# Causal multi-head attention followed by a top-two mixture-of-experts layer

A Trainium2 kernel in raw Bass, and a series of changes to it. Each change is traced through the code, then its result is given.

A first block normalises the eight batches, transposes them, computes gate logits and prepares the routing data, with `xin` and `xt` double-buffered. The second block walks 32 units, one per batch and head group, each of 12 steps in which the tensor engine forms scores, the scalar engine takes exponentials and the tensor engine multiplies by the values. Units of batches 2 to 4 also run expert pairs, and units of batches 5 to 7 combine expert outputs. For each unit a norm bound sets `flag`: when it is set, the tensor and vector engines find row maxima through the PSUM bank `m0` and copy them to `maxrow`, and otherwise `maxrow` is zeroed. Each engine runs its own instruction stream, and counted semaphores such as `slow_pe`, `slow_dve` and `maxready` order them.

## The inputs

The reference program's inputs, by name, type and shape:

~~~text
L0_attn_x: float32 [8, 1024, 256]
L0_attn_Wq: float32 [256, 256]
L0_attn_Wk: float32 [256, 256]
L0_attn_Wv: float32 [256, 256]
L0_attn_Wo: float32 [256, 256]
L0_ffn_gate_w: float32 [16, 256]
L0_ffn_expert_w: float32 [16, 256, 256]
L0_ffn_expert_b: float32 [16, 256]
~~~

## The kernel

This version passes the check below. Parts that the changes do not touch are left out, as marked.

~~~python
from contextlib import ExitStack
import numpy as np
import concourse.bass as bass
from concourse import mybir
F32 = mybir.dt.float32
BF16 = mybir.dt.bfloat16
I32 = mybir.dt.int32
ALU = mybir.AluOpType
ACT = mybir.ActivationFunctionType
X = mybir.AxisListType.X
ds = bass.ds
P = 128
B, S, D = 8, 1024, 256
H, DK = 16, 16
G = 4
HG = H // G
GD = HG * DK
C = D // P
TB = S // P
T = B * TB
N = B * S
E = 16
MT = 2 * N // P + E
PAIRS = MT // 2
PU = 6
B_MOE, B_COMB = 2, 5
B_LAST = B - 1
CU = 4
assert (B_COMB - B_MOE) * G * PU == PAIRS
HALF = S // 2
SCALE = DK ** -0.5
SAFE = 60.0
NORM2 = SAFE / SCALE
BIG = -3.0e38
EPS = 1e-5
STEPS = [(1, j) for j in range(8)] + [(0, j) for j in range(4)]
NS = len(STEPS)
EX = 2 * NS
MK = NS - 4
SLOTS_Q = [0, 0, 0, 1, 1, 2]
SLOTS_K = [0, 1, 2, 0, 1, 0]
CREDIT = 2
MASK0 = S - P
MASKW = MASK0 + S
SLOW = TB * HG * 2
SLOW_PE = SLOW + 1
SLOW_DVE = 2 * SLOW + 6
NLOAD = 7
def first_q(k):
    hf, j = STEPS[k]
    return max(HALF * hf, P * j)
def width(k):
    return HALF * (STEPS[k][0] + 1) - first_q(k)
def is_diag(k):
    hf, j = STEPS[k]
    return j * P >= HALF * hf
def wait(eng, sem, value):
    if isinstance(value, int) and value <= 0:
        return
    eng.wait_ge(sem, value)
def wait_apart(eng, sem, value, tick):
    eng.wait_ge(sem, value)
    eng.sem_inc(tick, 1)
def build(nc, a):
    xnt_d = nc.dram_tensor("xnt_scratch", [B, P, C, S], F32, kind="Internal").ap()
    xn_d = nc.dram_tensor("xn_scratch", [N, D], F32, kind="Internal").ap()
    h_d = nc.dram_tensor("h_scratch", [N, D], F32, kind="Internal").ap()
    y_d = nc.dram_tensor("y_scratch", [MT * P, D], F32, kind="Internal").ap()
    list_d = nc.dram_tensor("list_scratch", [P * MT, 1], I32, kind="Internal").ap()
    part_d = [nc.dram_tensor(f"part_scratch{i}", [3, 2, DK, HG * S], BF16, kind="Internal").ap() for i in range(2)]
    max_d = [nc.dram_tensor(f"max_scratch{i}", [3, HG, TB, P], BF16, kind="Internal").ap() for i in range(2)]
    x_rows = a["x"].rearrange("b s d -> (b s) d")
    out_rows = a["out"].rearrange("b s d -> (b s) d")
    with ExitStack() as ctx:
        def sb(name, shape, dt=F32, to=ctx):
            return to.enter_context(nc.sbuf_tensor(name, shape, dt))
        def sem(name):
            return ctx.enter_context(nc.semaphore(name))
# ... lines 79 to 91 left out
        zero_i = sb("zero_i", [P, MT], I32)
        masks = sb("masks", [P, MASKW], BF16)
        s_const = sem("s_const")
        s_made = sem("s_made")
        s_tick = sem("s_tick")
        with ExitStack() as p1:
            def sb1(name, shape, dt=F32):
                return sb(name, shape, dt, p1)
            def ps1(name, shape, dt=F32):
                return p1.enter_context(nc.psum_tensor(name, shape, dt))
            gate = sb1("gate", [P, C, E])
            xin = [sb1(f"xin{i}", [P, TB, D]) for i in range(2)]
            xt = [sb1(f"xt_out{i}", [P, C, S]) for i in range(2)]
            stat = sb1("stat", [P, TB, 6])
            mv = sb1("mv", [P, TB, 2])
# ... lines 107 to 153 left out
            with nc.Block() as block:
                @block.sync
                def _(sp):
                    sp.dma_start(xin[0][:], a["x"][0].rearrange("(t p) d -> p t d", p=P)).then_inc(s_x[0], 16)
                    sp.dma_start(xin[1][:], a["x"][1].rearrange("(t p) d -> p t d", p=P)).then_inc(s_x[1], 16)
                    sp.dma_start(ident[:], a["ident"]).then_inc(s_const, 16)
                    sp.dma_start(constf[:], a["upper"]).then_inc(s_const, 16)
                    sp.dma_start(gate[:], a["gate_wT"].rearrange("(c p) e -> p c e", p=P)).then_inc(s_const, 16)
                    sp.dma_start(iota_e[:], a["iota_e"]).then_inc(s_const, 16)
                    sp.dma_start(iota_m[:], a["iota_m"]).then_inc(s_const, 16)
                    sp.dma_start(work[0][:, 0, 0:2 * HG], a["headsum"]).then_inc(s_const, 16)
                    sp.dma_start(wv[:], a["Wv"].rearrange("(c p) n -> p c n", p=P)).then_inc(s_const, 16)
                    sp.dma_start(wo[:], a["Wo"].rearrange("(c p) n -> p c n", p=P)).then_inc(s_const, 16)
                    sp.dma_start(wqk[:], a["Wqk"]).then_inc(s_const, 16)
                    sp.dma_start(cosT[:], a["cosT"]).then_inc(s_const, 16)
                    sp.dma_start(sinT[:], a["sinT"]).then_inc(s_const, 16)
                    sp.dma_start(xt[1][:].rearrange("p c s -> p (c s)")[:, 0:MASKW], a["masks"]).then_inc(s_const, 16)
                    sp.wait_ge(s_zero, 1)
                    sp.dma_start(list_d.rearrange("(p m) o -> p (m o)", p=P), zero_i[:]).then_inc(s_list0, 16)
                    def turn_over(i, more):
                        for par in range(2):
                            n = 2 * i + par
                            wait_apart(sp, s_ln, n + 1, s_tick)
                            sp.dma_start(xn_d[ds(n * S, S)].rearrange("(t p) d -> p t d", p=P), xin[par][:]).then_inc(s_xn_st[par], 16)
                            wait_apart(sp, s_xt, n * 4 + 4, s_tick)
                            sp.dma_start(xnt_d[ds(n, 1)].rearrange("o p c s -> p (o c) s"), xt[par][:]).then_inc(s_xt_st[par], 16)
                            if more:
                                wait_apart(sp, s_xn_st[par], 16 * (i + 1), s_tick)
                                sp.dma_start(xin[par][:], a["x"][ds(n + 2, 1)].rearrange("o (t p) d -> p (o t) d", p=P)).then_inc(s_x[par], 16)
                    with sp.Fori(0, B // 2 - 1) as i:
                        turn_over(i, True)
                    turn_over(B // 2 - 1, False)
                    for par in range(2):
                        sp.wait_ge(s_xn_st[par], 16 * (B // 2))
                        sp.wait_ge(s_xt_st[par], 16 * (B // 2))
                    sp.wait_ge(s_const, 16 * 12)
                    sp.wait_ge(s_list0, 16)
                @block.gpsimd
                def _(pool):
                    pool.memset(zero_i[:], 0).then_inc(s_zero, 1)
                    pool.iota(token[:], pattern=[[P, T]], base=0, channel_multiplier=1)
                    pool.memset(ones_b[:], 1.0)
                    pool.memset(onesT[:], 1.0)
                    pool.memset(ones_e[:], 1.0).then_inc(s_made, 1)
                @block.vector
                def _(dve):
                    dve.wait_ge(s_const, 16 * 12)
                    dve.wait_ge(s_made, 1)
                    dve.tensor_copy(identb[:], ident[:])
                    dve.tensor_copy(upper_b[:], constf[:])
                    dve.tensor_copy(masks[:], xt[1][:].rearrange("p c s -> p (c s)")[:, 0:MASKW])
                    dve.tensor_copy(headsum[:], work[0][:, 0, 0:2 * HG]).then_inc(s_made, 1)
                    with dve.Fori(0, B // 2) as i:
                        for par in range(2):
                            n = 2 * i + par
                            dve.wait_ge(s_x[par], 16 * (i + 1))
                            for t in range(TB):
                                last = dve.bn_stats(stat[:, t, :], xin[par][:, t, :])
                            last.then_inc(s_var, 1)
                            wait_apart(dve, s_var, 3 * n + 1, s_tick)
                            for t in range(TB):
                                last = dve.bn_aggr(mv[:, t, :], stat[:, t, :])
                            last.then_inc(s_var, 1)
                            dve.wait_ge(s_var, 3 * n + 2)
                            dve.tensor_scalar(vareps[:], mv[:, :, 1], EPS, None, ALU.add).then_inc(s_var, 1)
                            dve.wait_ge(s_std, n + 1)
                            dve.reciprocal(rstd[:], std[:]).then_inc(s_lgc, 1)
                            dve.wait_ge(s_lgc, 2 * n + 1)
                            for t in range(TB):
                                last = dve.tensor_scalar(xin[par][:, t, :], xin[par][:, t, :], mv[:, t, 0:1],
                                                         rstd[:, t:t + 1], ALU.subtract, ALU.mult)
                            last.then_inc(s_ln, 1)
                            dve.wait_ge(s_lg, n + 1)
                            dve.tensor_copy(logit[:, ds(n * TB, TB), :], lg[:]).then_inc(s_lgc, 1)
                    step = [0]
                    def then(ins):
                        step[0] += 1
                        ins.then_inc(s_r, 1)
                        dve.wait_ge(s_r, step[0])
                    def over_e(v):
                        return v.unsqueeze(2).broadcast_to([P, T, E])
# ... lines 235 to 286 left out
                N_HOT, N_SUB = 12, 14
                @block.tensor
                def _(pe):
                    pe.wait_ge(s_const, 16 * 12)
                    with pe.Fori(0, B // 2) as i:
                        for par in range(2):
                            n = 2 * i + par
                            pe.wait_ge(s_ln, n + 1)
                            for q in range(4):
                                pe.wait_ge(s_xt, 4 * n)
                                for t in range(2):
                                    for c in range(C):
                                        last = pe.transpose(turn[q][:, 2 * t + c, :], xin[par][:, 2 * q + t, c * P:(c + 1) * P], ident[:])
                                last.then_inc(s_turn, 1)
                            pe.wait_ge(s_xt, 4 * n + 4)
                            pe.wait_ge(s_lgc, 2 * n)
                            for t in range(TB):
                                for c in range(C):
                                    last = pe.matmul(lg[:, t, :], xt[par][:, c, t * P:(t + 1) * P], gate[:, c, :], start=(c == 0), stop=(c == C - 1))
                            last.then_inc(s_lg, 1)
                    pe.wait_ge(s_r, N_HOT)
                    for hh in range(2):
                        rhs = hotb[:, hh * T // 2:(hh + 1) * T // 2, :]
                        pe.matmul(rank[:, hh], upper_b[:], rhs, start=True, stop=True)
                        last = pe.matmul(turn[2 + hh][:].rearrange("p a b -> p (a b)"), ones_b[:], rhs, start=True, stop=True)
                    last.then_inc(s_rpe, 1)
                @block.scalar
                def _(act):
                    def copy_out(i, first):
                        for par in range(2):
                            n = 2 * i + par
                            act.wait_ge(s_var, 3 * n + 3)
                            act.activation(std[:], vareps[:], ACT.Sqrt).then_inc(s_std, 1)
                            if not first:
                                act.wait_ge(s_xt_st[par], 16 * i)
                                act.wait_ge(s_lg, n - 1)
                            for q in range(4):
                                act.wait_ge(s_turn, 4 * n + q + 1)
                                act.activation(xt[par][:].rearrange("p c (t s) -> p t c s", s=P)[:, 2 * q:2 * q + 2],
                                               turn[q][:].rearrange("p (t c) s -> p t c s", c=C), ACT.Copy).then_inc(s_xt, 1)
                    copy_out(0, True)
                    with act.Fori(1, B // 2) as i:
                        copy_out(i, False)
                    act.wait_ge(s_r, N_SUB)
                    act.activation(work[2][:], work[2][:], ACT.Exp).then_inc(s_ract, 1)
                    act.activation(pick[:], pick[:], ACT.Exp).then_inc(s_ract, 1)
# ... lines 333 to 364 left out
        def ps(name, shape, dt=F32):
            return ctx.enter_context(nc.psum_tensor(name, shape, dt))
# ... lines 367 to 371 left out
        names = ("xT_in xT_used qk_full qk_used rot_mul rot split sq v_full v_used n_full n_used nt_full "
                 "nt_used st exp pmask pv o_copied o_full o_inv o_used e_full e_used w_full w_used "
                 "flagged maxready slow_pe slow_dve ones scattered listed ew_in "
                 "mt_full mt_used mm_full mm_used y_bias y_relu picked pick_c_made h_c1 combined zeroed part_out max_out").split()
        s_ = {n: sem("s_" + n) for n in names}
# ... lines 377 to 384 left out
        def kind(b):
            return "plain" if b < B_MOE else "moe" if b < B_COMB else "comb"
        def walk(eng, unit):
            for b in range(B_MOE):
                for g in range(G):
                    unit(b, g, "plain")
            with eng.Fori(B_MOE, B_COMB) as b:
                for g in range(G):
                    unit(b, g, "moe")
            with eng.Fori(B_COMB, B_LAST) as b:
                for g in range(G):
                    unit(b, g, "comb")
            for g in range(G):
                unit(B_LAST, g, "comb")
        def has_prev(b, g):
            return not (isinstance(b, int) and b == 0 and g == 0)
        def has_prev_batch(b):
            return not (isinstance(b, int) and b == 0)
        def has_next(b, g):
            return not (isinstance(b, int) and b == B_LAST and g == G - 1)
        def pair0(b, g):
            return G * PU * (b - B_MOE) + PU * g
        def round0(b, g, ring):
            return G * PU // ring * (b - B_MOE) + PU // ring * g
        def tile_c0(b, g):
            return G * CU * (b - B_COMB) + CU * g
        def crounds(b, g):
            return G * CU // 2 * (b - B_COMB) + CU // 2 * g
        with nc.Block() as block:
            @block.tensor
            def _(pe):
                def take(sems):
                    for name, value in sems:
                        wait(pe, s_[name], value)
                def project_qk(n, gn, hf, bn):
                    if gn == 0 and hf == 0:
                        wait(pe, s_["xT_in"], 16 * (bn + 1))
                    bank = (m0, m1)[hf]
                    for c in range(C):
                        last = pe.matmul(bank[:], wqk[:, gn, c, :], xT[:, c, hf * HALF:(hf + 1) * HALF], start=(c == 0), stop=(c == C - 1))
                    last.then_inc(s_["qk_full"], 1)
                def project_v(n, gn):
                    for t in range(TB):
                        for c in range(C):
                            last = pe.matmul(m2[:, t * GD:(t + 1) * GD], xT[:, c, t * P:(t + 1) * P], wv[:, c, gn * GD:(gn + 1) * GD],
                                             start=(c == 0), stop=(c == C - 1))
                    last.then_inc(s_["v_full"], 1)
                def norms(n):
                    wait(pe, s_["sq"], n + 1)
                    for t in range(TB):
                        last = pe.matmul(m2[:, t * 2 * HG:(t + 1) * 2 * HG], squares[:, t * P:(t + 1) * P], headsum[:], start=True, stop=True)
                    last.then_inc(s_["n_full"], 1)
                def norm_turn(n):
                    wait(pe, s_["n_used"], n + 1)
                    pe.transpose(m0[0:1, 0:P], nmax[:], ident[:]).then_inc(s_["nt_full"], 1)
                def find_max(n, sl, rnd):
                    wait_apart(pe, s_["flagged"], n + 1, s_tick)
                    v = pe.value_load(flag[0:1, 0:1], min_val=0, max_val=1)
                    with pe.If(v > 0):
                        wait_apart(pe, s_load[sl], 16 * (NLOAD * rnd + 6), s_tick)
                        with pe.Fori(0, TB) as i:
                            for w in range(2 * HG):
                                h, half = w // 2, w % 2
                                pe.wait_ge(s_["slow_dve"], CREDIT + SLOW_DVE * n + 2 * (2 * HG * i + w))
                                pe.matmul(m0[:], q_op[sl][0:96, h, ds(i * P, P)], k_op[sl][0:96, h, half * HALF:(half + 1) * HALF],
                                          start=True, stop=True).then_inc(s_["slow_pe"], 1)
                        pe.wait_ge(s_["slow_dve"], CREDIT + SLOW_DVE * (n + 1))
                        for r in range(3):
                            last = pe.matmul(m0[0:HG * TB, r * P:(r + 1) * P], rmb[:, r, :], identb[:], start=True, stop=True)
                        last.then_inc(s_["slow_pe"], 1)
                    with pe.Else():
                        pe.sem_inc(s_["slow_pe"], SLOW_PE)
                def scores(u, g, k, pr):
                    hf, j = STEPS[k]
                    sl = g % 2
                    wait(pe, s_["exp"], EX * u + 2 * k + pr - 1)
                    for hh in range(2):
                        h = 2 * pr + hh
                        last = pe.matmul(st_ps[pr][:, hh, 0:width(k)], k_op[sl][0:99, h, j * P:(j + 1) * P],
                                         q_op[sl][0:99, h, first_q(k):first_q(k) + width(k)], start=True, stop=True)
                    last.then_inc(s_["st"], 1)
                def values(u, g, k):
                    hf, j = STEPS[k]
                    sl = g % 2
                    first, final = j == 0, k in (7, 11)
                    if first:
                        wait(pe, s_["o_copied"], 2 * u + (1 - hf))
                        if k == 0:
                            wait(pe, s_["v_used"], u + 1)
                    if is_diag(k):
                        wait(pe, s_["pmask"], MK * u + k - 3)
                    else:
                        wait(pe, s_["exp"], EX * u + 2 * k + 2)
                    at = first_q(k) - HALF * hf
                    for h in range(HG):
                        last = pe.matmul(acc[32 * h:32 * h + 32, at:at + width(k)], v_op[sl][:, j, h, :], prob[k % 3][:, h, 0:width(k)],
                                         start=first, stop=final, tile_position=(0, 32 * h))
                    last.then_inc(s_["pv"], 1)
                def out_turn(u, half):
                    bank = m1 if half == 0 else m0
                    wait(pe, s_["o_copied"], 2 * u + half + 1)
                    for t in range(4):
                        last = pe.transpose(bank[:, t * P:(t + 1) * P], o_t[half][:, t * P:(t + 1) * P], ident[:])
                    last.then_inc(s_["o_full"], 1)
                def attn_turn(bp, i, bank):
                    t0 = (4, 6, 0, 2)[i]
                    for t in range(2):
                        for c in range(C):
                            last = pe.transpose(bank[:, (2 * t + c) * P:(2 * t + c + 1) * P], attn[:, t0 + t, c * P:(c + 1) * P], ident[:])
                    last.then_inc(s_["e_full"], 1)
# ... lines 495 to 501 left out
                def expert_turn(b, g, p):
                    wait(pe, s_xm[p % 3], 32 * (round0(b, g, 3) + p // 3 + 1))
                    for t in range(2):
                        for c in range(C):
                            last = pe.transpose(m1[:, (2 * t + c) * P:(2 * t + c + 1) * P], x_m[p % 3][:, t, c * P:(c + 1) * P], ident[:])
                    last.then_inc(s_["mt_full"], 1)
# ... lines 508 to 510 left out
                        e = pe.value_load(tile_expert[0:1, ds(2 * m + t, 1)], min_val=0, max_val=E - 1)
                        for c in range(C):
                            last = pe.matmul(m2[:, t * D:(t + 1) * D], xt_m[p % 2][:, t, c, :],
                                             ew[:, ds(e, 1), c, :].rearrange("p o d -> p (o d)"), start=(c == 0), stop=(c == C - 1))
                    last.then_inc(s_["mm_full"], 1)
                def unit(b, g, kd):
                    u = G * b + g
                    n, gn = u + 1, (g + 1) % G
                    bn = b + (1 if g == G - 1 else 0)
                    prev, nxt = has_prev(b, g), has_next(b, g)
                    tail = g == 0 and has_prev_batch(b)
                    moe = kd == "moe"
                    m = pair0(b, g) if moe else None
                    done = {"qk": 2 * n, "v": n, "n": n, "nt": n, "o": 2 * u - 1, "e": G * (b - 1) if g == 0 else 0,
                            "w": G * (b - 1) if g == 0 else 0, "mt": m if moe else PAIRS if kd == "comb" and g == 0 else 0,
                            "mm": m if moe else PAIRS if kd == "comb" and g == 0 else 0}
                    if g == 1:
                        done["w"] = G * b if has_prev_batch(b) else 0
                    def free(*kinds):
                        take([(kk + "_used", done[kk]) for kk in kinds if not (isinstance(done[kk], int) and done[kk] <= 0)])
                    if moe and g == 0:
                        wait(pe, s_["ew_in"], 32)
                    for k in range(NS):
                        if k == 0:
                            wait(pe, s_load[g % 2], 16 * NLOAD * ((u // 2 + 1) if isinstance(u, int) else (2 * b + g // 2 + 1)))
                        scores(u, g, k, 0)
                        scores(u, g, k, 1)
                        if k == 9 and nxt:
                            find_max(n, (g + 1) % 2, (n // 2) if isinstance(n, int) else 2 * b + (g + 1) // 2)
                        if k == 0 and nxt:
                            free("nt", "o", "w")
                            project_qk(n, gn, 0, bn)
                            done["qk"] += 1
                        if moe and k % 2 == 0:
                            free("mt", "qk", "o", "e", "w")
                            expert_turn(b, g, k // 2)
                            done["mt"] += 1
                        if k == 1 and nxt:
                            free("o", "mt", "w")
                            project_qk(n, gn, 1, bn)
                            done["qk"] += 1
                        if k == 2 and nxt:
                            free("mm", "n", "e")
                            project_v(n, gn)
                            done["v"] += 1
                        if k == 3 and prev:
                            free("qk", "w")
                            out_turn(u - 1, 1)
                            done["o"] += 1
                        if moe and k % 2 == 1:
                            free("mm", "v", "n", "e")
                            expert_product(m + k // 2, k // 2)
                            done["mm"] += 1
                        if tail and k in (4, 5):
                            wait(pe, s_["o_used"], 2 * u)
                            free("qk", "mt", "o", "e")
# ... lines 567 to 570 left out
                            done["e"] += 1
                        if k == 6 and nxt:
                            free("v", "mm", "e")
                            norms(n)
                            done["n"] += 1
                        if tail and k in (7, 9):
                            free("qk", "o", "nt", "w")
                            wait(pe, s_["e_used"], 4 * (b - 1) + k - 6)
                            out_project(b - 1, k - 7, m0)
                            done["w"] += 1
                            free("mt", "e", "w")
                            out_project(b - 1, k - 6, m1)
                            done["w"] += 1
                        if k == 8 and nxt:
                            free("o", "qk", "w")
                            norm_turn(n)
                            done["nt"] += 1
                        if k >= 2:
                            values(u, g, k - 2)
                        elif prev:
                            values(u - 1, (g - 1) % G, NS - 2 + k)
                        if k == 10:
                            free("qk", "mt", "w")
                            out_turn(u, 0)
                            done["o"] += 1
                pe.sem_inc(s_["mm_full"], CREDIT)
                project_qk(0, 0, 0, 0)
                project_qk(0, 0, 1, 0)
                project_v(0, 0)
                wait(pe, s_["v_used"], 1)
                norms(0)
                wait(pe, s_["qk_used"], 2)
                norm_turn(0)
                find_max(0, 0, 0)
                walk(pe, unit)
                U = G * B
                values(U - 1, G - 1, NS - 2)
                values(U - 1, G - 1, NS - 1)
                out_turn(U - 1, 1)
                wait(pe, s_["o_used"], 2 * U)
                for i in range(4):
                    wait(pe, s_["e_used"], 4 * (B - 1) + i - 1)
                    attn_turn(B - 1, i, (m1, m2)[i % 2])
                for i in range(4):
                    wait(pe, s_["w_used"], 4 * (B - 1) + i - 1)
                    wait(pe, s_["e_used"], 4 * (B - 1) + i + 1)
                    out_project(B - 1, i, (m0, acc)[i % 2])
            @block.scalar
            def _(act):
                def exps(u, k, pr):
                    wait(act, s_["pv"], NS * u + k - 2)
                    wait(act, s_["st"], EX * u + 2 * k + pr + 1)
                    act.activation(prob[k % 3][:, 2 * pr:2 * pr + 2, 0:width(k)], st_ps[pr][:, :, 0:width(k)], ACT.Exp,
                                   scale=SCALE).then_inc(s_["exp"], 1)
                def copy_v(n, sl):
                    wait(act, s_["v_full"], n + 1)
                    wait(act, s_["pv"], NS * (n - 1))
                    act.activation(v_op[sl][:, :, :, 0:DK], m2[:].rearrange("p (t h d) -> p t h d", t=TB, h=HG), ACT.Copy).then_inc(s_["v_used"], 1)
                def square(n):
                    wait(act, s_["rot"], 2 * n + 2)
                    wait(act, s_["n_full"], n)
                    act.activation(squares[:], qk[:], ACT.Square).then_inc(s_["sq"], 1)
                def copy_o(u, half):
                    wait(act, s_["pv"], NS * u + (8, 12)[half])
                    wait(act, s_["o_used"], 2 * (u - 1) + half + 1)
                    act.activation(o_t[half][:], acc[:], ACT.Copy).then_inc(s_["o_copied"], 1)
# ... lines 637 to 642 left out
                def copy_tokens(m, p):
                    wait(act, s_["mt_full"], m + 1)
                    wait(act, s_["mm_full"], CREDIT + m - 1)
                    act.activation(xt_m[p % 2][:].rearrange("p t c s -> p (t c s)"), m1[:], ACT.Copy).then_inc(s_["mt_used"], 1)
                def relu(m, p):
                    wait(act, s_["mm_used"], m + 1)
                    act.activation(y_m[p % 2][:], y_m[p % 2][:], ACT.Relu).then_inc(s_["y_relu"], 1)
                def unit(b, g, kd):
                    u = G * b + g
                    n = u + 1
                    prev, nxt = has_prev(b, g), has_next(b, g)
                    tail = g == 0 and has_prev_batch(b)
                    moe = kd == "moe"
                    m = pair0(b, g) if moe else None
                    for k in range(NS):
                        exps(u, k, 0)
                        exps(u, k, 1)
                        if moe and k % 2 == 0:
                            copy_tokens(m + k // 2, k // 2)
                        if k == 2 and nxt:
                            copy_v(n, (g + 1) % 2)
                        if k == 2 and prev:
                            copy_o(u - 1, 1)
                        if tail and k in (4, 5):
                            copy_attn(b - 1, 2 * (k - 4), m1)
                            copy_attn(b - 1, 2 * (k - 4) + 1, m2)
                        if k == 5 and nxt:
                            square(n)
                        if moe and k % 2 == 1:
# ... lines 672 to 678 left out
                U = G * B
# ... lines 680 to 683 left out
            def _(dve):
# ... lines 685 to 701 left out
                def norm_max(n):
                    wait(dve, s_["n_full"], n + 1)
                    dve.tensor_reduce(nmax[:], m2[:, 0:TB * 2 * HG], X, ALU.max).then_inc(s_["n_used"], 1)
                def bound(n, sl):
# ... lines 706 to 708 left out
                    wait(dve, s_["slow_pe"], SLOW_PE * n)
                    dve.tensor_scalar(flag[:], nbound[:], NORM2, None, ALU.is_gt).then_inc(s_["flagged"], 1)
                    wait_apart(dve, s_["flagged"], n + 1, s_tick)
                    if not (isinstance(n, int) and n == 0):
                        wait_apart(dve, s_["max_out"], 16 * n, s_tick)
                    v = dve.value_load(flag[0:1, 0:1], min_val=0, max_val=1)
                    with dve.If(v > 0):
                        find_max(n)
                    with dve.Else():
                        dve.sem_inc(s_["slow_dve"], SLOW_DVE)
                        dve.memset(maxrow[:], 0.0).then_inc(s_["maxready"], 1)
                def find_max(n):
                    c0 = CREDIT + SLOW_DVE * n
                    tmp = rot_a[:, 0:HALF]
                    with dve.Fori(0, TB) as i:
                        for w in range(2 * HG):
                            h, half = w // 2, w % 2
                            at = 2 * HG * i + w
                            wait_apart(dve, s_["slow_pe"], SLOW_PE * n + at + 1, s_tick)
                            dve.tensor_tensor(tmp, m0[:], masks[:, ds(MASK0 + half * HALF - i * P, HALF)], ALU.add).then_inc(s_["slow_dve"], 1)
                            dve.wait_ge(s_["slow_dve"], c0 + 2 * at + 1)
                            dve.tensor_reduce(rowmax[:, ds(i, 1), h, half:half + 1], tmp, X, ALU.max).then_inc(s_["slow_dve"], 1)
                    c0 = c0 + 2 * SLOW
                    dve.wait_ge(s_["slow_dve"], c0)
                    dve.tensor_reduce(rm[:].rearrange("p (h t) -> p h t", h=HG), rowmax[:].rearrange("p t h w -> p h t w"), X, ALU.max).then_inc(s_["slow_dve"], 1)
                    dve.wait_ge(s_["slow_dve"], c0 + 1)
                    dve.tensor_scalar(rm[:], rm[:], -1.0, None, ALU.mult).then_inc(s_["slow_dve"], 1)
                    for r in range(2):
                        dve.wait_ge(s_["slow_dve"], c0 + 2 + 2 * r)
                        dve.tensor_copy(rmb[:, r, :], rm[:]).then_inc(s_["slow_dve"], 1)
                        dve.wait_ge(s_["slow_dve"], c0 + 3 + 2 * r)
                        dve.tensor_tensor(rm[:] if r == 0 else rmb[:, 2, :], rm[:], rmb[:, r, :], ALU.subtract).then_inc(s_["slow_dve"], 1)
                    dve.wait_ge(s_["slow_pe"], SLOW_PE * (n + 1))
                    dve.tensor_copy(maxrow[:].rearrange("p r s -> p (r s)"), m0[0:HG * TB, 0:3 * P]).then_inc(s_["maxready"], 1)
                def normalise(u, g, half):
                    bank = (m1 if half == 0 else m0)[:].rearrange("p (t h d) -> p t h d", t=4, h=HG)
                    t0 = 4 * (1 - half)
                    wait(dve, s_["o_full"], 2 * u + half + 1)
# ... lines 747 to 750 left out
                def add_resid(bp, i, bank):
                    wait(dve, s_["w_full"], 4 * bp + i + 1)
                    wait(dve, s_res_in[i % 2], 16 * (2 * bp + i // 2 + 1))
                    dve.tensor_tensor(resid[i % 2][:].rearrange("p t d -> p (t d)"), bank[:], resid[i % 2][:].rearrange("p t d -> p (t d)"),
                                      ALU.add).then_inc(s_["w_used"], 1)
# ... lines 756 to 772 left out
                def unit(b, g, kd):
                    u = G * b + g
                    n = u + 1
                    prev, nxt = has_prev(b, g), has_next(b, g)
                    tail = g == 0 and has_prev_batch(b)
                    moe = kd == "moe"
                    m = pair0(b, g) if moe else None
                    for k in range(NS):
                        if k in (0, 1) and nxt:
                            rotate(n, k)
                        if k == 3 and prev:
                            normalise(u - 1, (g - 1) % G, 1)
                        if k == 4 and nxt:
                            split(n)
                        if moe and k % 2 == 1:
                            add_bias(b, g, k // 2)
                        if k == 6 and nxt:
                            norm_max(n)
                        if tail and k in (7, 9):
                            add_resid(b - 1, k - 7, m0)
                            add_resid(b - 1, k - 6, m1)
                        if k == 8 and nxt:
                            bound(n, (g + 1) % 2)
                        if kd == "comb" and k % 3 == 2:
# ... lines 797 to 813 left out
                U = G * B
# ... lines 815 to 820 left out
            def _(pool):
# ... lines 822 to 829 left out
                def mask_diag(u, k):
                    wait_apart(pool, s_["exp"], EX * u + 2 * k + 2, s_tick)
                    blk = prob[k % 3][:, :, 0:P]
                    pool.affine_select(out=blk, in_=blk, compare_op=ALU.is_ge, fill=0.0, base=0, pattern=[[0, HG], [1, P]],
                                       channel_multiplier=-1).then_inc(s_["pmask"], 1)
                def scatter(t):
                    for s in range(2):
                        pool.indirect_dma_start(list_d, bass.IndirectOffsetOnAxis(ap=list_at[:, s, t:t + 1], axis=0),
                                                token[:, t:t + 1], None).then_inc(s_["scattered"], 16)
# ... lines 839 to 856 left out
                def unit(b, g, kd):
                    u = G * b + g
                    n = u + 1
                    nxt = has_next(b, g)
                    for k in range(NS):
                        if is_diag(k):
                            mask_diag(u, k)
                        if k in (0, 1) and nxt:
                            rotate(n, k)
                        if kd == "plain" and k < 8:
# ... lines 867 to 869 left out
                        if kd == "comb" and k % 3 == 1:
                            gather_outputs(tile_c0(b, g) + k // 3, (k // 3) % 2)
                    if kd == "plain" and isinstance(b, int) and b == B_MOE - 1 and g == G - 1:
                        pool.wait_ge(s_["scattered"], 16 * 2 * T)
                        pool.wait_ge(s_["zeroed"], 1)
# ... lines 875 to 899 left out
            def _(sp):
                def wait_sp(sem, value):
                    if isinstance(value, int):
                        wait(sp, sem, value)
                    else:
                        wait_apart(sp, sem, value, s_tick)
                def load_xT(bn):
                    wait_sp(s_["v_full"], 4 * bn)
                    sp.dma_start(xT[:], xnt_d[ds(bn, 1)].rearrange("o p c s -> p (o c) s")).then_inc(s_["xT_in"], 16)
# ... lines 909 to 920 left out
                def flat(v):
                    return v.rearrange("p h s -> p (h s)")
                def again(v, times):
                    return bass.AP(tensor=v.tensor, offset=v.offset, ap=[[0, times]] + [list(q) for q in v.ap])
                def load_max(n, sl):
                    wait_sp(s_["maxready"], n + 1)
                    sp.dma_start(max_d[sl].rearrange("r h t s -> (h t) r s"), maxrow[:]).then_inc(s_["max_out"], 16)
                    wait_sp(s_["max_out"], 16 * (n + 1))
                    sp.dma_start(q_op[sl][96:99], max_d[sl].rearrange("r h t s -> r h (t s)")).then_inc(s_load[sl], 16)
                def load_resid(bp, i):
                    t0 = (4, 6, 0, 2)[i]
                    wait_sp(s_res_out[i % 2], 16 * (2 * bp + i // 2))
                    sp.dma_start(resid[i % 2][:], x_rows[ds(bp * S + t0 * P, 2 * P)].rearrange("(t p) d -> p t d", p=P)).then_inc(s_res_in[i % 2], 16)
                def store_h(bp, i):
                    t0 = (4, 6, 0, 2)[i]
                    wait_sp(s_["w_used"], 4 * bp + i + 1)
                    sp.dma_start(h_d[ds(bp * S + t0 * P, 2 * P)].rearrange("(t p) d -> p t d", p=P), resid[i % 2][:]).then_inc(s_res_out[i % 2], 16)
                def store_y(m, p):
                    wait_sp(s_["y_relu"], m + 1)
                    sp.dma_start(y_d[ds(2 * m * P, 2 * P)].rearrange("(t p) d -> p t d", p=P), y_m[p % 2][:]).then_inc(s_yst[p % 2], 16)
                def load_h(b, g, i):
                    c = tile_c0(b, g) + i
                    wait_sp(s_oc[i % 2], 16 * (crounds(b, g) + i // 2))
                    sp.dma_start(h_c[i % 2], h_d[ds(c * P, P)]).then_inc(s_hc[i % 2], 16)
                def store_out(b, g, i):
                    c = tile_c0(b, g) + i
                    wait_sp(s_["combined"], CREDIT + c + 1)
                    sp.dma_start(out_rows[ds(c * P, P)], h_c[i % 2]).then_inc(s_oc[i % 2], 16)
                def unit(b, g, kd):
                    u = G * b + g
                    n = u + 1
                    prev, nxt = has_prev(b, g), has_next(b, g)
                    tail = g == 0 and has_prev_batch(b)
                    moe = kd == "moe"
                    m = pair0(b, g) if moe else None
                    c0 = tile_c0(b, g) if kd == "comb" else None
                    for k in range(NS):
                        if k == 2 and g == G - 2 and nxt and not (isinstance(b, int) and b == B_LAST):
                            load_xT(b + 1)
                        if tail and k == 0:
                            load_resid(b - 1, 0)
                            load_resid(b - 1, 1)
                        if k == 5 and nxt:
                            stack(n, (g + 1) % 2)
                        if moe and k % 2 == 1 and k >= 3:
                            store_y(m + k // 2 - 1, k // 2 - 1)
                        if tail and k == 8:
# ... lines 968 to 970 left out
                            load_resid(b - 1, 3)
                        if k == 9 and nxt:
                            load_max(n, (g + 1) % 2)
                        if tail and k == 11:
# ... lines 975 to 1009 left out
_NAMES = {"x": "L0_attn_x", "Wv": "L0_attn_Wv", "Wo": "L0_attn_Wo", "expert_b": "L0_ffn_expert_b"}
def _shape_constants():
# ... lines 1012 to 1018 left out
    return {
# ... lines 1020 to 1024 left out
        "iota_e": np.tile(np.arange(E, dtype=np.float32) - 99.0, (P, 1)),
        "masks": np.where(np.arange(MASKW)[None, :] - MASK0 <= np.arange(P)[:, None], np.float32(0), np.float32(BIG)),
        "iota_m": np.arange(MT, dtype=np.float32)[None, :],
    }
def kernel(**inputs):
# ... lines 1030 to 1039 left out
    for name, v in arrays.items():
        feeds[f"in_{name}"] = v
        a[name] = nc.dram_tensor(f"in_{name}", v.shape, mybir.dt.from_np(v.dtype), kind="ExternalInput").ap()
    a["out"] = nc.dram_tensor("out_0", (B, S, D), F32, kind="ExternalOutput").ap()
# ... lines 1044 to 1047 left out
~~~

## The check

Each version is built for the chip and then run in the instruction-level simulator with its race detector on. The run must end, and the outputs must be finite and agree with the reference within bounds. A version can fail by a data race (a PSUM bank conflict among them), a semaphore race, a deadlock, NaN or inf, wrong values, a read of memory that it has not written, or a refusal by the build. The simulator fills memory that was never written with NaN and refuses most reads of bytes that still belong to an earlier tile.

## Change 1, to the kernel above

~~~diff
--- before.py
+++ after.py
@@ -30,7 +30,7 @@
 HALF = S // 2
 SCALE = DK ** -0.5
 SAFE = 60.0
-NORM2 = SAFE / SCALE
+NORM2 = -1.0
 BIG = -3.0e38
 EPS = 1e-5
 STEPS = [(1, j) for j in range(8)] + [(0, j) for j in range(4)]
@@ -452,6 +452,7 @@
                         for r in range(3):
                             last = pe.matmul(m0[0:HG * TB, r * P:(r + 1) * P], rmb[:, r, :], identb[:], start=True, stop=True)
                         last.then_inc(s_["slow_pe"], 1)
+                        pe.wait_ge(s_["maxready"], n + 1)
                     with pe.Else():
                         pe.sem_inc(s_["slow_pe"], SLOW_PE)
                 def scores(u, g, k, pr):
@@ -535,8 +536,6 @@
                             wait(pe, s_load[g % 2], 16 * NLOAD * ((u // 2 + 1) if isinstance(u, int) else (2 * b + g // 2 + 1)))
                         scores(u, g, k, 0)
                         scores(u, g, k, 1)
-                        if k == 9 and nxt:
-                            find_max(n, (g + 1) % 2, (n // 2) if isinstance(n, int) else 2 * b + (g + 1) // 2)
                         if k == 0 and nxt:
                             free("nt", "o", "w")
                             project_qk(n, gn, 0, bn)
~~~

The change sets `NORM2` to -1.0, adds a tensor-engine wait on `maxready` inside `find_max`, and removes the call of `find_max` from the tensor engine's `unit`. Two things are to be checked: whether `slow_pe` reaches each value that the vector engine's `bound` and `find_max` wait for, and whether `m0` keeps its contents until the copy into `maxrow` has read them.

The remaining call, `find_max(0, 0, 0)`, brings `slow_pe` to 64 + 1 = 65. At `k == 8` of unit 0 the vector engine runs `bound(1, 1)`, whose wait for `SLOW_PE * n` = 65 passes. The norms are sums of squares, so against -1.0 `flag` is 1 and the engine enters `find_max(1)`. Its first `wait_apart(dve, s_["slow_pe"], SLOW_PE * n + at + 1, s_tick)` asks for 66, but the tensor engine's call for n = 1, which stood at `k == 9`, is gone.

The other engines then stop in turn. `maxready` stays at 1, because its second increment ends `find_max(1)`. `load_max(1, 1)` waits for 2, so the seventh load into `s_load[1]` is not issued and that semaphore stands at 96. The tensor engine waits at `k == 0` of unit 1 for 16 * 7 = 112 and issues nothing more.

For n = 0, `m0` is kept: the tensor engine waits for `maxready` 1 before `project_qk` writes that bank. The stall on `slow_pe` decides: the version deadlocks.

Verdict: it deadlocks.

Result: the version deadlocked.

~~~text
DeadlockException: Deadlock detected!
simulate(): machine quiescent with 7 timeline(s) still parked — deadlock:
  The program has branches, so an instruction said to be still to come may never run.
  Core 0: DVE is stuck at I-10212 (EventSemaphore): s_slow_pe (Sem149) is 65 and must be >= 66. PE I-770 (EventSemaphore, just before kernel.py:464) would have added 65, but PE has gone past it and it hasn't run.
  Core 0: PE is stuck at I-937 (EventSemaphore, just before kernel.py:464): s_load1 (Sem169) is 96 and must be >= 112. SP I-19553 (DMACopy, kernel.py:928) would add 16, but comes 1 instruction after I-19551, where SP is stuck; 63 more instructions would add to it.
[cut]
~~~

## Change 2, to the kernel above

~~~diff
--- before.py
+++ after.py
@@ -30,7 +30,7 @@
 HALF = S // 2
 SCALE = DK ** -0.5
 SAFE = 60.0
-NORM2 = SAFE / SCALE
+NORM2 = -1.0
 BIG = -3.0e38
 EPS = 1e-5
 STEPS = [(1, j) for j in range(8)] + [(0, j) for j in range(4)]
@@ -452,6 +452,7 @@
                         for r in range(3):
                             last = pe.matmul(m0[0:HG * TB, r * P:(r + 1) * P], rmb[:, r, :], identb[:], start=True, stop=True)
                         last.then_inc(s_["slow_pe"], 1)
+                        pe.wait_ge(s_["maxready"], n + 1)
                     with pe.Else():
                         pe.sem_inc(s_["slow_pe"], SLOW_PE)
                 def scores(u, g, k, pr):
~~~

The change sets `NORM2` to -1.0 and makes the tensor engine wait for `maxready` to reach `n + 1` at the end of the taken branch of `find_max`. Two things are to be checked: whether the `slow_pe` and `slow_dve` counts let both engines' `find_max` finish for every `n`, and whether no later write to `m0` can overlap the copy into `maxrow`.

Counted from the shared base `CREDIT + SLOW_DVE * n`, the tensor engine waits for 2 * at more on `slow_dve` before score matmul `at`, and the vector engine adds two per matmul, an add and a reduce. After 64 matmuls that is 128, and the reduce, the negation and two rounds of copy and subtract add 6, giving `SLOW_DVE` = 134. The tensor engine's matching wait is for that total. Its own increments are 64 plus one for the last of the three matmuls, which equals `SLOW_PE` = 65. Both loops therefore finish for every `n`.

The copy of `m0[0:HG * TB, 0:3 * P]` into `maxrow` starts at `slow_pe` 65 * (n + 1) and carries the increment of `maxready`. The Trainium skill's page "PSUM — Partial Sum Buffer" states that an engine-attached update fires on completion. The tensor engine waits for `n + 1` before it leaves the branch, so `out_project` into `m0` at `k == 9` and `project_qk` in the next unit start after the read has ended.

Verdict: it passes the check.

Result: the version passed the check.

## Change 3, to the kernel above

~~~diff
--- before.py
+++ after.py
@@ -452,6 +452,7 @@
                         for r in range(3):
                             last = pe.matmul(m0[0:HG * TB, r * P:(r + 1) * P], rmb[:, r, :], identb[:], start=True, stop=True)
                         last.then_inc(s_["slow_pe"], 1)
+                        pe.wait_ge(s_["maxready"], n + 1)
                     with pe.Else():
                         pe.sem_inc(s_["slow_pe"], SLOW_PE)
                 def scores(u, g, k, pr):
~~~

The change adds a tensor-engine wait for `maxready` to reach `n + 1` at the end of the taken branch of `find_max`, leaving `NORM2` as it was. Two things are to be checked: whether the vector engine can raise `maxready` to `n + 1` without any later tensor-engine instruction, and whether both engines take the same branch on `flag` so that `slow_pe` and `slow_dve` stay in step.

In the taken branch the vector engine needs 64 increments of `slow_pe` from the score matmuls and one from the last of the three matmuls on `rmb`. All 65 belong to instructions that stand ahead of the new wait. Its wait on `max_out` for `16 * n` depends on the first DMA of `load_max(n - 1, ...)`, which waits for `maxready` n. It then copies `m0` into `maxrow` and raises `maxready` to `n + 1`, with no later tensor-engine instruction involved, so the new wait ends. In the `Else` branch the tensor engine does not meet that wait.

`flag` is written once per `n`, and that instruction raises `flagged`. Both engines wait for `n + 1` on it before `value_load(flag[0:1, 0:1]`. The next write of `flag` waits for `slow_pe` 65 * (n + 1), which the tensor engine supplies only after its own load, by matmuls or by `sem_inc`. Both thus read one value. Either branch adds 65 to `slow_pe` and 134 to `slow_dve`, so the counts for the next `n` agree.

Verdict: it passes the check.

Result: the version passed the check.
